# A change to a kernel

A Trainium2 kernel in raw Bass. Each change is traced through the code before it is run; then its result is given, and at the end why.

## The inputs

The reference program's inputs, by name, type and shape:

~~~text
x: float32 [12500, 64]
src: int32 [212500]
dst: int32 [212500]
edge_attr_32: float32 [212500, 32]
edge_type_200: int32 [212500]
L0_gnn_r: float32 [200, 64]
L0_gnn_W: float32 [64, 64]
L1_gnn_W1: float32 [64, 160]
L1_gnn_b1: float32 [64]
L1_gnn_W2: float32 [64, 64]
L1_gnn_b2: float32 [64]
L1_gnn_w_ih: float32 [192, 64]
L1_gnn_w_hh: float32 [192, 64]
L1_gnn_b_ih: float32 [192]
L1_gnn_b_hh: float32 [192]
L2_gnn_W1: float32 [64, 128]
L2_gnn_b1: float32 [128]
L2_gnn_W2: float32 [128, 64]
L2_gnn_b2: float32 [64]
L2_gnn_eps: float32 [1]
L3_gnn_W_l: float32 [64, 64]
L3_gnn_b_l: float32 [64]
L3_gnn_W_r: float32 [64, 64]
~~~

## The kernel

This version passes the check below. Parts that the changes do not touch are left out, as marked.

~~~python
from contextlib import ExitStack
import concourse.bass as bass
from concourse import mybir
ALU = mybir.AluOpType
ACT = mybir.ActivationFunctionType
AX_X = mybir.AxisListType.X
F32 = mybir.dt.float32
BF16 = mybir.dt.bfloat16
I32 = mybir.dt.int32
P = 128
N_NODES = 12500
N_EDGES = 212500
F = 64
EDGE_F = 32
HID = 128
J = 104
NP = J * P
JG = 4
GN = JG * P
GROUPS = J // JG
CHUNKS = 4
JC = J // CHUNKS
# ... lines 23 to 28 left out
EP = TILES * P
# ... lines 30 to 33 left out
EPS = 1e-5
# ... lines 35 to 38 left out
assert GROUPS % 2 == 0 and J % CHUNKS == 0 and PAD_NODE + P <= NP <= PACK * P and HALF <= P
def need(eng, sem, value):
    if not (isinstance(value, int) and value <= 0):
        eng.wait_ge(sem, value)
def first_then_loop(eng, n):
# ... lines 44 to 50 stand in the diff
            return c.enter_context(nc.sbuf_tensor(name, shape, dt))
        def psum(c, name, shape, dt=F32):
            return c.enter_context(nc.psum_tensor(name, shape, dt))
        def lasting_sem(name):
            return ctx.enter_context(nc.semaphore(name))
        stage_sems = []
        def sem(name):
            stage_sems.append(nc.alloc_semaphore(name=name))
            return stage_sems[-1]
# ... lines 60 to 66 left out
        h2_tab = nc.dram_tensor("h2_tab", [NP, F], F32).ap()
# ... lines 68 to 72 left out
        x_nm = sb(ctx, "x_nm", [P, J, F])
        h_nm = sb(ctx, "h_nm", [P, J, F])
        acc_t = sb(ctx, "acc_t", [P, NP])
# ... lines 76 to 81 left out
        rcnt = sb(ctx, "rcnt", [P, J])
# ... lines 83 to 86 left out
        ident = sb(ctx, "ident", [P, P])
        identb = sb(ctx, "identb", [P, P], BF16)
        iotab = sb(ctx, "iotab", [P, P], BF16)
        pidx = sb(ctx, "pidx", [P, 1])
        spare_row = sb(ctx, "spare_row", [P, 1])
        earlier = sb(ctx, "earlier", [P, P])
        zero_t = sb(ctx, "zero_t", [P, P])
# ... lines 94 to 102 stand in the diff
        b22_sb = sb(ctx, "b22_sb", [P, F])
        eps1 = sb(ctx, "eps1", [P, 1])
        wl3_sb = sb(ctx, "wl3_sb", [F, F])
        wr3_sb = sb(ctx, "wr3_sb", [F + 1, F])
        passed = lasting_sem("passed")
        def hold(eng, semaphore, value):
            if not (isinstance(value, int) and value <= 0):
                eng.wait_ge(semaphore, value)
                eng.sem_inc(passed, 1)
        slot_done = [[lasting_sem(f"slot_done{b}_{k}") for k in range(K)] for b in range(2)]
# ... lines 113 to 168 stand in the diff
        with ExitStack() as ph:
            norm = Norm(ph, 0, dinv)
            cols_i = sb(ph, "cols_i", [P, 2, TILES], I32)
            hi_b = sb(ph, "hi_b", [P, TILES], BF16)
            one_lo = sb(ph, "one_lo", [P, 2, P, K], BF16)
            one_hi = sb(ph, "one_hi", [P, 2, J, K], BF16)
            iota_k = sb(ph, "iota_k", [P, P, K], BF16)
# ... lines 176 to 182 stand in the diff
            rows = sb(ph, "rows", [1, 5, SUPERS])
            deg = sb(ph, "deg", [P, 3, J])
# ... lines 185 to 190 stand in the diff
            ranges_ready, ranges_turned, range_cols, ranges_spread = (
                sem("ranges_ready"), sem("ranges_turned"), sem("range_cols"), sem("ranges_spread"))
# ... lines 193 to 198 stand in the diff
                    sp.dma_start(cols_i[:, 0, :], src_cols).then_inc(ids_in, 16)
                    sp.dma_start(cols_i[:, 1, :], dst_cols).then_inc(ids_in, 16)
                    sp.dma_start(x_nm[:, :, :], by_node(x_in)).then_inc(x_loaded, 16)
                    sp.wait_ge(zeros_ready, 1)
                    for k in range(PARTS):
                        sp.dma_start(parts[k].rearrange("(p j) f -> p (j f)", p=P),
                                     acc_t[:, 0:(J + 1) * F]).then_inc(zeroed, 16)
# ... lines 206 to 208 left out
                def _(pool):
                    pool.iota(iota_i[:, :], [[1, P]], base=0, channel_multiplier=0).then_inc(iotas, 1)
                    pool.iota(pidx_i[:, :], [[1, 1]], base=0, channel_multiplier=1).then_inc(iotas, 1)
                    pool.memset(zero_b[:, :], 0.0).then_inc(zero_ready, 1)
                    pool.memset(zero_t[:, :], 0.0).then_inc(zero_ready, 1)
# ... lines 214 to 232 stand in the diff
                    def step(ins):
                        nonlocal n
                        n += 1
                        ins.then_inc(prep, 1)
# ... lines 237 to 242 left out
                    step(dve.tensor_copy(iota_k[:, :, :], iotab[:, :, None].to_broadcast([P, P, K])))
                    step(dve.tensor_scalar(ident[:, :], iotab[:, :], pidx[:, 0:1], None, ALU.is_equal))
                    step(dve.tensor_scalar(identb[:, :], iotab[:, :], pidx[:, 0:1], None, ALU.is_equal))
                    step(dve.tensor_scalar(earlier[:, :], iotab[:, :], pidx[:, 0:1], None, ALU.is_lt))
# ... lines 247 to 255 stand in the diff
                    step(dve.tensor_copy(dstf[:, 0:TILES], cols_i[:, 1, :]))
                    settled()
# ... lines 258 to 268 left out
                    dve.tensor_reduce(range_p[:, 0, :], by_step, AX_X, ALU.min).then_inc(ranges_ready, 1)
                    dve.tensor_reduce(range_p[:, 1, :], by_step, AX_X, ALU.max).then_inc(ranges_ready, 1)
# ... lines 271 to 331 left out
                def _(pe):
# ... lines 333 to 340 left out
                    pe.matmul(ps_deg[:, 0:J], identb[:, :], zero_b[:, 0:J], start=True, stop=False,
                              skip_group_check=True)
                    for i in first_then_loop(pe, HALF):
                        for b in range(2):
# ... lines 345 to 347 left out
                            for k in range(K):
                                last = pe.matmul(ps_deg[:, 0:J], one_lo[:, b, :, k], one_hi[:, b, :, k], start=False,
                                                 stop=False, skip_group_check=True)
                            last.then_inc(counted, 1)
                    pe.wait_ge(range_cols, 1)
                    for c in range(2):
                        for row, column in enumerate((0, 2, 3)):
                            last = pe.matmul(ps_b[:, row, c * P:c * P + HALF],
# ... lines 356 to 361 stand in the diff
        def window_parts(i, b, eng, table=meta):
            return window_parts_of(2 * i + b, eng, table)
        def before(eng, s):
            return eng.value_load(cumx[0:1, bass.ds(s, 1)], min_val=0, max_val=SUPERS * P)
        def further(eng, base, w):
            return nc.s_assert_within(base + (w + 1) * P, 0, BASE_MAX, skip_runtime_bounds_check_because=
                                      "windows end with the one that holds the greatest destination")
        end_stage()
        with ExitStack() as ph:
# ... lines 371 to 386 left out
            win_in = [sem(f"l0_win_in{b}") for b in range(2)]
            win_x, rel_f, rel_ready, dst_spread, src_spread = (
                sem(f"l0_{n}") for n in ("win_x", "rel_f", "rel_ready", "dst_spread", "src_spread"))
            hot_ready, same_ready, dup_ready, ndup_ready, small, at_ready = (
                sem(f"l0_{n}") for n in ("hot_ready", "same_ready", "dup_ready", "ndup_ready", "small", "at_ready"))
# ... lines 392 to 395 left out
            with nc.Block() as block:
# ... lines 397 to 469 left out
                def _(pe):
# ... lines 471 to 493 left out
                    for i in first_then_loop(pe, HALF):
                        for b in range(2):
# ... lines 496 to 521 left out
                            pe.matmul(ps_msg[:, b, K - 1, :], zero_t[:, :], u_win[:, b, :], start=False, stop=True,
                                      skip_group_check=True).then_inc(msg_done, 1)
# ... lines 524 to 560 left out
        with ExitStack() as ph:
# ... lines 562 to 570 left out
            HJ = J // 2
# ... lines 572 to 577 left out
                def _(sp):
                    for c in range(2):
                        for k in range(PARTS):
                            sp.dma_start(sums[k][:, c * HJ:(c + 1) * HJ, :],
                                         by_node(parts[k])[:, c * HJ:(c + 1) * HJ, :]).then_inc(part_in[k][c], 16)
                @block.gpsimd
                def _(pool):
                    for c in range(2):
                        for k in (2, 3):
                            pool.wait_ge(part_in[k][c], 16)
                        cc = slice(c * HJ, (c + 1) * HJ)
                        pool.tensor_tensor(sums[2][:, cc, :], sums[2][:, cc, :], sums[3][:, cc, :],
                                           ALU.add).then_inc(pairs_added, 1)
# ... lines 591 to 638 left out
                def _(act):
                    for i in first_then_loop(act, GROUPS // 2):
                        for b in range(2):
                            g = 2 * i + b
                            act.wait_ge(agg_turned, g + 1)
                            need(act, out_ready, g - 1)
                            nc.scalar.activation(agg_t[:, b, :, :], ps_at[:, b, 0:2, :], ACT.Copy).then_inc(agg_t_ready, 1)
            c3.close()
            norm = Norm(ph, 1, smalls_before=5 * CHUNKS)
            h_st = sb(ph, "h_st", [P, 2, JG, F])
            h_t = sb(ph, "h_t", [P, 2, 2, P])
            ab = sb(ph, "ab", [P, 2, 2, JG, F])
            ps_ht = psum(ph, "ps_ht", [P, 2, 4, P])
            ps_ab = psum(ph, "ps_ab", [P, 2, 2, 4 * F])
            staged, turned, turned_copied, ab_done, ab_copied = (
                sem(f"n1_{n}") for n in ("staged", "turned", "turned_copied", "ab_done", "ab_copied"))
# ... lines 655 to 668 left out
                def _(pool):
                    pool.wait_ge(normed, 2 * CHUNKS)
                    for i in first_then_loop(pool, GROUPS // 2):
                        for b in range(2):
                            g = 2 * i + b
                            hold(pool, turned, g - 1)
                            pool.tensor_copy(h_st[:, b, :, :], h_nm[:, bass.ds(g * JG, JG), :]).then_inc(staged, 1)
# ... lines 676 to 693 left out
                def _(act):
                    norm.activation(act)
                    for i in first_then_loop(act, GROUPS // 2):
                        for b in range(2):
                            g = 2 * i + b
                            act.wait_ge(turned, g + 1)
                            need(act, ab_done, g - 1)
                            nc.scalar.activation(h_t[:, b, :, :], ps_ht[:, b, 0:2, :], ACT.Copy).then_inc(turned_copied, 1)
# ... lines 702 to 730 left out
        with ExitStack() as ph:
# ... lines 732 to 749 left out
            iota_set, cleared, ones_ready, win_x, rel_f, rel_ready, dst_spread, hot_t_ready, hot_ready = (
# ... lines 751 to 754 left out
            pre_main, pre_done, pre_added, act_ready, seg_main, acc_done = (
                sem(f"l1_{n}") for n in ("pre_main", "pre_done", "pre_added", "act_ready", "seg_main", "acc_done"))
            with nc.Block() as block:
                @block.sync
                def _(sp):
                    for i in first_then_loop(sp, TURNS):
                        for r in range(RING):
# ... lines 762 to 767 left out
                            sp.dma_start(edge[:, r, :], edge_t[:, bass.ds(s * ST, ST)]).then_inc(edge_in[r], 16)
                            sp.dma_start(b_win[:, r, :], b_tab[bass.ds(base, P), :]).then_inc(win_in[r], 16)
                            with sp.If(more > 0):
                                seen = before(sp, s)
                                with sp.Fori(0, more) as w:
                                    hold(sp, pre_main, s + 1)
                                    hold(sp, prex_done, seen + w + 1)
                                    sp.dma_start(b_win[:, r, :],
                                                 b_tab[bass.ds(further(sp, base, w), P), :]).then_inc(win_x, 16)
                                    hold(sp, win_x, (seen + w + 1) * 16)
                @block.gpsimd
                def _(pool):
                    gather_rows(pool, idx, idx_in, a_tab, a_rows, landed, pre_added)
                @block.vector
                def _(dve):
                    def one_hots(b, offsets):
# ... lines 784 to 793 stand in the diff
                        dve.tensor_scalar(rel[:, b, :], dstf[:, bass.ds(s * K, K)], base_all[:, bass.ds(s, 1)], -1.0,
                                          ALU.subtract, ALU.max).then_inc(rel_f, 1)
                        dve.wait_ge(rel_f, s + 1)
                        dve.tensor_scalar(relb[:, b, :], rel[:, b, :], float(P), None, ALU.min).then_inc(rel_ready, 1)
                    def accumulate(b, s, base):
                        cols = acc_t[0:F + 1, bass.ds(base, P)]
                        need(dve, acc_done, s)
                        dve.wait_ge(seg_main, s + 1)
                        dve.tensor_tensor(cols, cols, ps_seg[0:F + 1, b, 0, :], ALU.add).then_inc(acc_done, 1)
# ... lines 803 to 865 left out
                def _(pe):
# ... lines 867 to 894 left out
                    for i in first_then_loop(pe, TURNS):
                        for r in range(RING):
# ... lines 897 to 932 left out
                            pe.matmul(ps_pre[:, b, K - 1, :], zero_t[:, :], b_win[:, r, :], start=False, stop=True,
                                      skip_group_check=True).then_inc(pre_done, 1)
# ... lines 935 to 938 left out
                def _(act):
                    act.wait_ge(ones_ready, 1)
                    for i in first_then_loop(act, TURNS):
                        for r in range(RING):
                            s = RING * i + r
                            b = r % 2
                            hold(act, pre_added, s + 1)
# ... lines 946 to 970 stand in the diff
                    sp.dma_start(cnt_tab.rearrange("(a j) p -> a (j p)", a=1), acc_t[F:F + 1, :]).then_inc(cnt_out, 16)
# ... lines 972 to 1085 stand in the diff
                rows_of = sb(ph, f"h_rows{layer}", [P, RING, K, F])
                rel = sb(ph, f"rel{layer}", [P, K])
                hot = sb(ph, f"hot{layer}", [P, 2, K, P])
                ps_seg = psum(ph, f"ps_seg{layer}", [P, 2, 4, P])
                ps_iota = psum(ph, f"ps_iota{layer}", [P, 4, P])
                idx_in = [sem(f"l{layer}_idx_in{r}") for r in range(RING)]
                landed = [sem(f"l{layer}_landed{r}") for r in range(RING)]
                cleared, iota_set, rel_ready, hot_ready, seg_main, seg_done, acc_done, segx_hot, segx_done = (
                    sem(f"l{layer}_{n}") for n in ("cleared", "iota_set", "rel_ready", "hot_ready", "seg_main",
                                                   "seg_done", "acc_done", "segx_hot", "segx_done"))
                with nc.Block() as block:
                    @block.sync
                    def _(sp):
                        load_indices(sp, idx, idx_in, landed)
                    @block.gpsimd
                    def _(pool):
                        gather_rows(pool, idx, idx_in, table, rows_of, landed, seg_done)
                    @block.vector
                    def _(dve):
# ... lines 1105 to 1108 left out
                        dve.memset(acc_t[0:F, :], 0.0).then_inc(cleared, 1)
                        dve.wait_ge(iota_set, 1)
                        dve.wait_ge(cleared, 1)
                        for i in first_then_loop(dve, TURNS):
                            for r in range(RING):
# ... lines 1114 to 1122 left out
                                cols = acc_t[0:F, bass.ds(base, P)]
# ... lines 1124 to 1165 left out
        with ExitStack() as ph:
            c6 = ExitStack()
            h_st = sb(c6, "h_st6", [P, 2, JG, F])
# ... lines 1169 to 1174 left out
            staged, turned, z_ready, hid_done, hid_ready, out_ready, upd_ready, x_done = (
                sem(f"n3_{n}") for n in ("staged", "turned", "z_ready", "hid_done", "hid_ready", "out_ready",
                                         "upd_ready", "x_done"))
            with nc.Block() as block:
                @block.gpsimd
                def _(pool):
                    for i in first_then_loop(pool, GROUPS // 2):
                        for b in range(2):
                            g = 2 * i + b
                            hold(pool, turned, g - 1)
                            pool.tensor_copy(h_st[:, b, :, :], h_nm[:, bass.ds(g * JG, JG), :]).then_inc(staged, 1)
                @block.tensor
                def _(pe):
                    def turn(b, g):
                        pe.wait_ge(staged, g + 1)
                        hold(pe, z_ready, g - 1)
                        for q in range(JG):
                            last = pe.transpose(ps_h[:, b, q * P:(q + 1) * P], h_st[:, b, q, :], ident[:, :])
                        last.then_inc(turned, 1)
# ... lines 1194 to 1220 left out
                def _(dve):
                    def finish(b, g):
                        cols = bass.ds(g * JG, JG)
                        dve.wait_ge(out_ready, g + 1)
                        dve.tensor_tensor(upd[:, b, :, :], ps_out[:, b, 0:JG, :],
                                          b22_sb[:, None, :].to_broadcast([P, JG, F]), ALU.add).then_inc(upd_ready, 1)
                        dve.wait_ge(upd_ready, g + 1)
                        dve.tensor_tensor(x_nm[:, cols, :], x_nm[:, cols, :], upd[:, b, :, :], ALU.add).then_inc(x_done, 1)
# ... lines 1229 to 1241 left out
            norm = Norm(ph, 3, smalls_before=13 * CHUNKS)
            with nc.Block() as block:
                @block.vector
                def _(dve):
                    norm.vector(dve)
                @block.scalar
                def _(act):
                    norm.activation(act)
                @block.sync
                def _(sp):
                    norm.store(sp, h3_tab, 2)
# ... lines 1253 to 1255 left out
        with ExitStack() as ph:
            h_st = sb(ph, "h_st7", [P, 2, JG, F])
            acc_st = sb(ph, "acc_st", [F, 2, GN])
            h_t = sb(ph, "h_t7", [F + 1, 2, GN])
# ... lines 1260 to 1263 left out
            ones_set, staged, acc_staged, turned, h_t_ready, l_done, r_done, meaned, summed, x_done, stored = (
                sem(f"n4_{n}") for n in ("ones_set", "staged", "acc_staged", "turned", "h_t_ready", "l_done", "r_done",
                                         "meaned", "summed", "x_done", "stored"))
            with nc.Block() as block:
# ... lines 1268 to 1300 left out
                def _(act):
                    for i in first_then_loop(act, GROUPS // 2):
                        for b in range(2):
                            g = 2 * i + b
                            act.wait_ge(turned, g + 1)
                            need(act, r_done, g - 1)
                            nc.scalar.activation(h_t[0:F, b, :], ps_h[:, b, :], ACT.Copy).then_inc(h_t_ready, 1)
                @block.vector
                def _(dve):
                    dve.memset(h_t[F:F + 1, :, :], 1.0).then_inc(ones_set, 1)
                    for i in first_then_loop(dve, GROUPS // 2):
                        for b in range(2):
                            g = 2 * i + b
                            cols = bass.ds(g * JG, JG)
# ... lines 1315 to 1320 left out
                            dve.tensor_tensor(lin[:, b, :, :], lin[:, b, :, :], ps_r[:, b, 0:JG, :],
                                              ALU.add).then_inc(summed, 1)
                            dve.wait_ge(summed, g + 1)
                            dve.scalar_tensor_tensor(out=x_nm[:, cols, :], in0=lin[:, b, :, :], scalar=0.0,
                                                     in1=x_nm[:, cols, :], op0=ALU.max, op1=ALU.add).then_inc(x_done, 1)
                @block.sync
                def _(sp):
                    for c in range(2):
                        cc = slice(c * (J // 2), (c + 1) * (J // 2))
                        sp.wait_ge(x_done, (c + 1) * GROUPS // 2)
                        sp.dma_start(by_node(out)[:, cc, :], x_nm[:, cc, :]).then_inc(stored, 16)
                    sp.wait_ge(stored, 32)
def _laid_out(v, np):
    def f32(shape):
        return np.zeros(shape, np.float32)
# ... lines 1336 to 1342 left out
    edge_t = f32((EDGE_F + 1, EP))
    edge_t[:EDGE_F, :N_EDGES] = v["edge_attr_32"].T
    edge_t[EDGE_F] = 1.0
    def twice(w):
        a = f32((2 * F, 2 * F))
        a[:F, :F] = w
# ... lines 1349 to 1358 stand in the diff
        "src_cols": ids["src"].T,
        "dst_cols": ids["dst"].T,
        "edge_t": edge_t,
# ... lines 1362 to 1371 stand in the diff
        "b22": v["L2_gnn_b2"][None],
        "eps_in": v["L2_gnn_eps"][None],
        "wl3": v["L3_gnn_W_l"].T,
        "wr3b": np.concatenate([v["L3_gnn_W_r"].T, v["L3_gnn_b_l"][None]], 0),
# ... lines 1376 to 1389 left out
~~~

## The check

Each version is built for the chip and then run in the instruction-level simulator with its race detector on. The run must end, and the outputs must be finite and agree with the reference within bounds. A version can fail by a data race, a semaphore race, a deadlock, NaN or inf, wrong values, a read of memory that it has not written, or a refusal by the build. The simulator fills memory that was never written with NaN and refuses most reads of bytes that still belong to an earlier tile.

## Change 1, to the kernel above

~~~diff
--- before.py
+++ after.py
@@ -44,7 +44,7 @@
     yield 0
     with eng.Fori(1, n) as i:
         yield i
-def gnn_kernel(nc, x_in, src_steps, src_cols, dst_cols, edge_t, w0bd, w1ab, w1c, w2b, wgate, bih, bhh,
+def gnn_kernel(nc, x_in, src_steps, src_cols, dst_cols, edge_t, w0bd, w1ab, w1c, w2x, wihx, whx,
                w21, b21, w22, b22, eps_in, wl3, wr3b, out):
     with ExitStack() as ctx:
         def sb(c, name, shape, dt=F32):
@@ -94,9 +94,8 @@
         w0_sb = sb(ctx, "w0_sb", [P, P])
         w1ab_sb = sb(ctx, "w1ab_sb", [P, 2 * P])
         w1c_sb = sb(ctx, "w1c_sb", [EDGE_F + 1, F])
-        w2_sb = sb(ctx, "w2_sb", [F + 1, F])
-        wg_sb = sb(ctx, "wg_sb", [P, 4 * F])
-        bg_sb = sb(ctx, "bg_sb", [P, 4 * F])
+        whx_sb = sb(ctx, "whx_sb", [P, 2, 3 * F])
+        wc_sb = sb(ctx, "wc_sb", [F + 2, 4 * F])
         w21_sb = sb(ctx, "w21_sb", [F, HID])
         b21_sb = sb(ctx, "b21_sb", [HID, 1])
         w22_sb = sb(ctx, "w22_sb", [HID, F])
@@ -113,56 +112,58 @@
         (centered, squared, var_ready, rooted, normed, table_stored, ln_small) = (
             lasting_sem(n) for n in ("centered", "squared", "var_ready", "rooted", "normed", "table_stored", "ln_small"))
         class Norm:
-            def __init__(self, c, turn, scale=None, smalls_before=0):
+            def __init__(self, c, turn, scale=None, smalls_before=0, bounds=None):
                 self.sq = sb(c, f"sq_{turn}", [P, J, F])
                 self.st = sb(c, f"st_{turn}", [P, 5, J])
                 self.scale = scale
                 self.chunks_before = turn * CHUNKS
-                self.smalls_before = smalls_before
+                self.smalls = smalls_before
+                bounds = bounds or [c * JC for c in range(CHUNKS + 1)]
+                self.chunks = [slice(bounds[c], bounds[c + 1]) for c in range(CHUNKS)]
+            def small(self, dve, ins):
+                ins.then_inc(ln_small, 1)
+                self.smalls += 1
+                dve.wait_ge(ln_small, self.smalls)
+            def center(self, dve, c):
+                st, cc = self.st, self.chunks[c]
+                width = cc.stop - cc.start
+                self.small(dve, dve.tensor_reduce(st[:, 0, cc], x_nm[:, cc, :], AX_X, ALU.add))
+                self.small(dve, dve.tensor_scalar(st[:, 1, cc], st[:, 0, cc], -1.0 / F, None, ALU.mult))
+                dve.tensor_tensor(h_nm[:, cc, :], x_nm[:, cc, :], st[:, 1, cc, None].to_broadcast([P, width, F]),
+                                  ALU.add).then_inc(centered, 1)
+            def variance(self, dve, c):
+                st, cc = self.st, self.chunks[c]
+                dve.wait_ge(squared, self.chunks_before + c + 1)
+                self.small(dve, dve.tensor_reduce(st[:, 2, cc], self.sq[:, cc, :], AX_X, ALU.add))
+                dve.tensor_scalar(st[:, 3, cc], st[:, 2, cc], 1.0 / F, EPS, ALU.mult, ALU.add).then_inc(var_ready, 1)
+            def rescale(self, dve, c):
+                st, cc = self.st, self.chunks[c]
+                width = cc.stop - cc.start
+                dve.wait_ge(rooted, self.chunks_before + c + 1)
+                self.small(dve, dve.reciprocal(st[:, 1, cc], st[:, 4, cc]))
+                if self.scale is not None:
+                    self.small(dve, dve.tensor_tensor(st[:, 1, cc], st[:, 1, cc], self.scale[:, cc], ALU.mult))
+                dve.scalar_tensor_tensor(out=h_nm[:, cc, :], in0=h_nm[:, cc, :], scalar=0.0,
+                                         in1=st[:, 1, cc, None].to_broadcast([P, width, F]), op0=ALU.max,
+                                         op1=ALU.mult).then_inc(normed, 1)
             def vector(self, dve):
-                st, before, n = self.st, self.chunks_before, self.smalls_before
-                parts_of = [slice(c * JC, (c + 1) * JC) for c in range(CHUNKS)]
-                for c, cc in enumerate(parts_of):
-                    dve.tensor_reduce(st[:, 0, cc], x_nm[:, cc, :], AX_X, ALU.add).then_inc(ln_small, 1)
-                    n += 1
-                    dve.wait_ge(ln_small, n)
-                    dve.tensor_scalar(st[:, 1, cc], st[:, 0, cc], -1.0 / F, None, ALU.mult).then_inc(ln_small, 1)
-                    n += 1
-                    dve.wait_ge(ln_small, n)
-                    dve.tensor_tensor(h_nm[:, cc, :], x_nm[:, cc, :], st[:, 1, cc, None].to_broadcast([P, JC, F]),
-                                      ALU.add).then_inc(centered, 1)
-                for c, cc in enumerate(parts_of):
-                    dve.wait_ge(squared, before + c + 1)
-                    dve.tensor_reduce(st[:, 2, cc], self.sq[:, cc, :], AX_X, ALU.add).then_inc(ln_small, 1)
-                    n += 1
-                    dve.wait_ge(ln_small, n)
-                    dve.tensor_scalar(st[:, 3, cc], st[:, 2, cc], 1.0 / F, EPS, ALU.mult,
-                                      ALU.add).then_inc(var_ready, 1)
-                for c, cc in enumerate(parts_of):
-                    dve.wait_ge(rooted, before + c + 1)
-                    dve.reciprocal(st[:, 1, cc], st[:, 4, cc]).then_inc(ln_small, 1)
-                    n += 1
-                    dve.wait_ge(ln_small, n)
-                    if self.scale is not None:
-                        dve.tensor_tensor(st[:, 1, cc], st[:, 1, cc], self.scale[:, cc], ALU.mult).then_inc(ln_small, 1)
-                        n += 1
-                        dve.wait_ge(ln_small, n)
-                    dve.scalar_tensor_tensor(out=h_nm[:, cc, :], in0=h_nm[:, cc, :], scalar=0.0,
-                                             in1=st[:, 1, cc, None].to_broadcast([P, JC, F]), op0=ALU.max,
-                                             op1=ALU.mult).then_inc(normed, 1)
+                for part in (self.center, self.variance, self.rescale):
+                    for c in range(CHUNKS):
+                        part(dve, c)
+            def square(self, act, c):
+                cc = self.chunks[c]
+                act.wait_ge(centered, self.chunks_before + c + 1)
+                nc.scalar.activation(self.sq[:, cc, :], h_nm[:, cc, :], ACT.Square).then_inc(squared, 1)
+            def root(self, act, c):
+                cc = self.chunks[c]
+                act.wait_ge(var_ready, self.chunks_before + c + 1)
+                nc.scalar.activation(self.st[:, 4, cc], self.st[:, 3, cc], ACT.Sqrt).then_inc(rooted, 1)
             def activation(self, act):
-                before = self.chunks_before
-                for c in range(CHUNKS):
-                    cc = slice(c * JC, (c + 1) * JC)
-                    act.wait_ge(centered, before + c + 1)
-                    nc.scalar.activation(self.sq[:, cc, :], h_nm[:, cc, :], ACT.Square).then_inc(squared, 1)
-                for c in range(CHUNKS):
-                    cc = slice(c * JC, (c + 1) * JC)
-                    act.wait_ge(var_ready, before + c + 1)
-                    nc.scalar.activation(self.st[:, 4, cc], self.st[:, 3, cc], ACT.Sqrt).then_inc(rooted, 1)
+                for part in (self.square, self.root):
+                    for c in range(CHUNKS):
+                        part(act, c)
             def store(self, sp, table, stored_before):
-                for c in range(CHUNKS):
-                    cc = slice(c * JC, (c + 1) * JC)
+                for c, cc in enumerate(self.chunks):
                     sp.wait_ge(normed, self.chunks_before + c + 1)
                     sp.dma_start(by_node(table)[:, cc, :], h_nm[:, cc, :]).then_inc(table_stored, 16)
                 sp.wait_ge(table_stored, 16 * CHUNKS * (stored_before + 1))
@@ -176,7 +177,8 @@
             iota_i = sb(ph, "iota_i", [P, P], I32)
             pidx_i = sb(ph, "pidx_i", [P, 1], I32)
             zero_b = sb(ph, "zero_b", [P, J], BF16)
-            bias_i = sb(ph, "bias_i", [P, 3 * F])
+            w2x_sb = sb(ph, "w2x_sb", [F + 2, F + 2])
+            wihx_sb = sb(ph, "wihx_sb", [F + 2, 4 * F])
             range_p = sb(ph, "range_p", [P, 2, SUPERS])
             range_c = sb(ph, "range_c", [HALF, 2, 4])
             more_i = sb(ph, "more_i", [HALF, 2, 2], I32)
@@ -185,6 +187,7 @@
             ps_deg = psum(ph, "ps_deg", [P, 512])
             ps_t = psum(ph, "ps_t", [P, 4, P])
             ps_b = psum(ph, "ps_b", [P, 3, 2 * P])
+            ps_wc = psum(ph, "ps_wc", [P, 512])
             ids_in, x_loaded, w_loaded, biases_in = sem("ids_in"), sem("x_loaded"), sem("w_loaded"), sem("biases_in")
             iotas, zeros_ready, zeroed, idents = sem("iotas"), sem("zeros_ready"), sem("zeroed"), sem("idents")
             prep = sem("prep")
@@ -193,6 +196,7 @@
             los, his, counted = sem("los"), sem("his"), sem("counted")
             zero_ready, codes_ready, deg_ready, deg_rooted = (
                 sem("zero_ready"), sem("codes_ready"), sem("deg_ready"), sem("deg_rooted"))
+            b2_negated, gate_folded, gate_kept = sem("b2_negated"), sem("gate_folded"), sem("gate_kept")
             with nc.Block() as block:
                 @block.sync
                 def _(sp):
@@ -214,19 +218,20 @@
                     pool.memset(acc_t[:, 0:(J + 1) * F], 0.0).then_inc(zeros_ready, 1)
                 @block.scalar
                 def _(act):
-                    loads = ((w0_sb, w0bd), (w1ab_sb, w1ab), (w1c_sb, w1c), (w2_sb, w2b), (wg_sb, wgate),
+                    loads = ((w0_sb, w0bd), (w1ab_sb, w1ab), (w1c_sb, w1c), (w2x_sb, w2x), (wihx_sb, wihx), (whx_sb, whx),
                              (w21_sb, w21), (b21_sb, b21), (w22_sb, w22), (wl3_sb, wl3), (wr3_sb, wr3b))
                     for tile, source in loads:
-                        act.dma_start(tile[:, :], source).then_inc(w_loaded, 16)
+                        act.dma_start(tile[...], source).then_inc(w_loaded, 16)
                     act.dma_start(b22_sb[:, :], b22.to_broadcast([P, F])).then_inc(w_loaded, 16)
-                    act.dma_start(bias_i[:, :], bih.to_broadcast([P, 3 * F])).then_inc(biases_in, 16)
-                    act.dma_start(bg_sb[:, 0:2 * F], bhh[:, 0:2 * F].to_broadcast([P, 2 * F])).then_inc(biases_in, 16)
-                    act.dma_start(bg_sb[:, 3 * F:4 * F], bhh[:, 2 * F:3 * F].to_broadcast([P, F])).then_inc(biases_in, 16)
                     act.dma_start(eps1[:, :], eps_in.to_broadcast([P, 1])).then_inc(biases_in, 16)
                     act.wait_ge(w_loaded, 16 * (len(loads) + 1))
+                    nc.scalar.activation(w2x_sb[0:F, F + 1:F + 2], w2x_sb[0:F, F:F + 1], ACT.Copy,
+                                         scale=-1.0).then_inc(b2_negated, 1)
                     act.wait_ge(deg_ready, 1)
                     nc.scalar.activation(deg[:, 2, :], deg[:, 0, :], ACT.Sqrt).then_inc(deg_rooted, 1)
                     norm.activation(act)
+                    act.wait_ge(gate_folded, 1)
+                    nc.scalar.activation(wc_sb[:, :], ps_wc[0:F + 2, 0:4 * F], ACT.Copy).then_inc(gate_kept, 1)
                 @block.vector
                 def _(dve):
                     n = 0
@@ -247,9 +252,7 @@
                     step(dve.tensor_scalar(spare_row[:, :], pidx[:, :], float(NP), None, ALU.add))
                     settled()
                     dve.sem_inc(idents, 1)
-                    dve.wait_ge(biases_in, 64)
-                    step(dve.tensor_tensor(bg_sb[:, 0:2 * F], bg_sb[:, 0:2 * F], bias_i[:, 0:2 * F], ALU.add))
-                    step(dve.tensor_copy(bg_sb[:, 2 * F:3 * F], bias_i[:, 2 * F:3 * F]))
+                    dve.wait_ge(biases_in, 16)
                     step(dve.tensor_scalar(eps1[:, :], eps1[:, :], 1.0, None, ALU.add))
                     dve.wait_ge(ids_in, 32)
                     step(dve.tensor_copy(srcf[:, :], cols_i[:, 0, :]))
@@ -356,6 +359,9 @@
                                              range_c[:, c, column:column + 1].to_broadcast([HALF, P]),
                                              ident[0:HALF, 0:HALF], start=True, stop=True)
                     last.then_inc(ranges_spread, 1)
+                    pe.wait_ge(b2_negated, 1)
+                    pe.matmul(ps_wc[0:F + 2, 0:4 * F], w2x_sb[:, :], wihx_sb[:, :], start=True,
+                              stop=True).then_inc(gate_folded, 1)
         def window_parts_of(s, eng, table=meta):
             word = eng.value_load(table[0:1, bass.ds(s, 1)], min_val=0, max_val=BASE_MAX * PACK + PACK - 1)
             return word // PACK, word % PACK
@@ -784,10 +790,11 @@
                         return dve.tensor_tensor(hot[:, b, :, :], ps_iota[:, 0:1, :].to_broadcast([P, K, P]),
                                                  offsets[:, :, None].to_broadcast([P, K, P]), ALU.is_equal)
                     dve.tensor_copy(ps_iota[:, 0, :], iotab[:, :]).then_inc(iota_set, 1)
-                    dve.memset(acc_t[:, :], 0.0).then_inc(cleared, 1)
+                    dve.memset(acc_t[0:F, :], 0.0).then_inc(cleared, 1)
+                    dve.memset(acc_t[F:F + 2, :], 1.0).then_inc(cleared, 1)
                     dve.memset(act_rows[:, :, :, :], 1.0).then_inc(ones_ready, 1)
                     dve.wait_ge(iota_set, 1)
-                    dve.wait_ge(cleared, 1)
+                    dve.wait_ge(cleared, 2)
                     def relate(b, s):
                         need(dve, dst_spread, s - 1)
                         need(dve, hot_ready, s - 1)
@@ -946,25 +953,24 @@
                             nc.scalar.activation(act_rows[:, b, :, 0:F], pre[:, b, :, :], ACT.Relu).then_inc(act_ready, 1)
         end_stage()
         with ExitStack() as ph:
-            c5 = ExitStack()
-            h_st = sb(c5, "h_st5", [P, 2, JG, F])
-            acc_st = sb(c5, "acc_st5", [F + 1, 2, GN])
-            ha_t = sb(c5, "ha_t", [P, 2, GN])
-            gates = sb(c5, "gates", [P, 2, JG, 4 * F])
-            rz = sb(c5, "rz", [P, 2, JG, 2 * F])
-            cand = sb(c5, "cand", [P, 2, JG, F])
-            new = sb(c5, "new", [P, 2, JG, F])
-            mix = sb(c5, "mix", [P, 2, JG, F])
-            cnt_j = sb(c5, "cnt_j", [J, P])
-            cnt_n = sb(c5, "cnt_n", [P, J])
-            ps_ha = psum(c5, "ps_ha", [P, 2, GN])
-            ps_g = psum(c5, "ps_g", [P, 2, JG, 4 * F])
-            ps_c = psum(c5, "ps_c", [P, 512])
+            GBUF = 3
+            HBUF = 2
+            ends = (8, 15, 21, GROUPS)
+            norm = Norm(ph, 2, smalls_before=9 * CHUNKS, bounds=[0] + [e * JG for e in ends])
+            h_t = sb(ph, "h_t5", [P, HBUF, 2, P])
+            rz = sb(ph, "rz", [P, GBUF, JG, 2 * F])
+            cand = sb(ph, "cand", [P, GBUF, JG, F])
+            new = sb(ph, "new", [P, GBUF, JG, F])
+            mix = sb(ph, "mix", [P, GBUF, JG, F])
+            cnt_j = sb(ph, "cnt_j", [J, P])
+            cnt_n = sb(ph, "cnt_n", [P, J])
+            ps_g = psum(ph, "ps_g", [P, GBUF, JG, 4 * F])
+            ps_ht = psum(ph, "ps_ht5", [P, HBUF, 4, P])
             cnt_out, cnt_back, cnt_turned, cnt_copied, cnt_max = (
                 sem(f"n2_{n}") for n in ("cnt_out", "cnt_back", "cnt_turned", "cnt_copied", "cnt_max"))
-            acc_staged, staged, ha_done, ha_copied, g_done, g_biased, rz_ready, rh, pre_n, n_ready, d1, d2, d3, x_done = (
-                sem(f"n2_{n}") for n in ("acc_staged", "staged", "ha_done", "ha_copied", "g_done", "g_biased", "rz_ready", "rh",
-                                         "pre_n", "n_ready", "d1", "d2", "d3", "x_done"))
+            h_turned, h_t_ready, g_done, rz_ready, rh, pre_n, n_ready, d1, d2, d3, x_done = (
+                sem(f"n2_{n}") for n in ("h_turned", "h_t_ready", "g_done", "rz_ready", "rh", "pre_n", "n_ready", "d1",
+                                         "d2", "d3", "x_done"))
             with nc.Block() as block:
                 @block.sync
                 def _(sp):
@@ -972,114 +978,119 @@
                     sp.wait_ge(cnt_out, 16)
                     sp.dma_start(cnt_j[:, :], cnt_tab).then_inc(cnt_back, 16)
                     sp.wait_ge(cnt_back, 16)
+                    norm.store(sp, h2_tab, 1)
+                @block.tensor
+                def _(pe):
+                    def turn(g):
+                        if g >= HBUF:
+                            pe.wait_ge(h_t_ready, g - HBUF + 1)
+                        for q in range(2):
+                            j = g * JG + 2 * q
+                            last = pe.transpose(ps_ht[:, g % HBUF, q, :],
+                                                h_nm[:, j:j + 2, :].rearrange("p a f -> p (a f)"), ident[:, :])
+                        last.then_inc(h_turned, 1)
+                    turn(0)
+                    for g in range(GROUPS):
+                        if g + 1 < GROUPS:
+                            turn(g + 1)
+                        pe.wait_ge(h_t_ready, g + 1)
+                        if g >= GBUF:
+                            pe.wait_ge(pre_n, g - GBUF + 1)
+                        for q in range(JG):
+                            j = g * JG + q
+                            pe.matmul(ps_g[:, g % GBUF, q, :], acc_t[0:F + 2, j * P:(j + 1) * P], wc_sb[:, :],
+                                      start=True, stop=False, skip_group_check=True)
+                            last = pe.matmul(ps_g[:, g % GBUF, q, 0:3 * F], h_t[:, g % HBUF, q // 2, :],
+                                             whx_sb[:, q % 2, :], start=False, stop=True, skip_group_check=True)
+                        last.then_inc(g_done, 1)
+                    pe.wait_ge(cnt_back, 16)
+                    pe.transpose(ps_ht[:, 0, 2, 0:J], cnt_j[:, :], ident[0:J, 0:J]).then_inc(cnt_turned, 1)
+                @block.scalar
+                def _(act):
+                    def keep_turned(g):
+                        act.wait_ge(h_turned, g + 1)
+                        if g >= HBUF:
+                            act.wait_ge(g_done, g - HBUF + 1)
+                        nc.scalar.activation(h_t[:, g % HBUF, :, :], ps_ht[:, g % HBUF, 0:2, :],
+                                             ACT.Copy).then_inc(h_t_ready, 1)
+                    def tanh(g):
+                        act.wait_ge(pre_n, g + 1)
+                        if g >= GBUF:
+                            act.wait_ge(d3, g - GBUF + 1)
+                        nc.scalar.activation(new[:, g % GBUF, :, :], cand[:, g % GBUF, :, :],
+                                             ACT.Tanh).then_inc(n_ready, 1)
+                    keep_turned(0)
+                    keep_turned(1)
+                    for g in range(GROUPS):
+                        act.wait_ge(g_done, g + 1)
+                        if g >= GBUF:
+                            act.wait_ge(d2, g - GBUF + 1)
+                        nc.scalar.activation(rz[:, g % GBUF, :, :], ps_g[:, g % GBUF, :, 0:2 * F],
+                                             ACT.Sigmoid).then_inc(rz_ready, 1)
+                        if g + 2 < GROUPS:
+                            keep_turned(g + 2)
+                        if g >= 1:
+                            tanh(g - 1)
+                        for c, end in enumerate(ends[:-1]):
+                            if g == end + 2:
+                                norm.square(act, c)
+                            if g == end + 3:
+                                norm.root(act, c)
+                    tanh(GROUPS - 1)
+                    norm.square(act, CHUNKS - 1)
+                    norm.root(act, CHUNKS - 1)
+                    act.wait_ge(cnt_turned, 1)
+                    nc.scalar.activation(cnt_n[:, :], ps_ht[:, 0, 2, 0:J], ACT.Copy).then_inc(cnt_copied, 1)
                 @block.gpsimd
                 def _(pool):
-                    def blend(b, g):
-                        cols = bass.ds(g * JG, JG)
+                    for g in range(GROUPS):
+                        cols = slice(g * JG, (g + 1) * JG)
+                        b = g % GBUF
                         pool.wait_ge(n_ready, g + 1)
-                        need(pool, x_done, g - 1)
-                        pool.tensor_tensor(mix[:, b, :, :], h_st[:, b, :, :], new[:, b, :, :], ALU.subtract).then_inc(d1, 1)
+                        if g >= GBUF:
+                            pool.wait_ge(x_done, g - GBUF + 1)
+                        pool.tensor_tensor(mix[:, b, :, :], h_nm[:, cols, :], new[:, b, :, :], ALU.subtract).then_inc(d1, 1)
                         pool.wait_ge(d1, g + 1)
                         pool.tensor_tensor(mix[:, b, :, :], mix[:, b, :, :], rz[:, b, :, F:2 * F], ALU.mult).then_inc(d2, 1)
-                    for i in first_then_loop(pool, GROUPS // 2):
-                        for b in range(2):
-                            g = 2 * i + b
-                            hold(pool, ha_done, g - 1)
-                            hold(pool, d1, g - 1)
-                            pool.tensor_copy(h_st[:, b, :, :], h_nm[:, bass.ds(g * JG, JG), :]).then_inc(staged, 1)
-                            if not (isinstance(g, int) and g == 0):
-                                blend(1 - b, g - 1)
-                    blend(1, GROUPS - 1)
-                @block.tensor
-                def _(pe):
-                    pe.wait_ge(cnt_back, 16)
-                    pe.transpose(ps_c[:, 0:J], cnt_j[:, :], ident[0:J, 0:J]).then_inc(cnt_turned, 1)
-                    def gate_sums(b, g):
-                        pe.wait_ge(ha_copied, g + 1)
-                        need(pe, g_biased, g - 1)
-                        for q in range(JG):
-                            last = pe.matmul(ps_g[:, b, q, :], ha_t[:, b, q * P:(q + 1) * P], wg_sb[:, :],
-                                             start=True, stop=True)
-                        last.then_inc(g_done, 1)
-                    for i in first_then_loop(pe, GROUPS // 2):
-                        for b in range(2):
-                            g = 2 * i + b
-                            pe.wait_ge(staged, g + 1)
-                            hold(pe, ha_copied, g - 1)
-                            for q in range(JG):
-                                pe.transpose(ps_ha[0:F, b, q * P:(q + 1) * P], h_st[:, b, q, :], ident[:, :])
-                            pe.wait_ge(acc_staged, g + 1)
-                            pe.matmul(ps_ha[F:2 * F, b, :], w2_sb[:, :], acc_st[:, b, :],
-                                      start=True, stop=True).then_inc(ha_done, 1)
-                            if not (isinstance(g, int) and g == 0):
-                                gate_sums(1 - b, g - 1)
-                    gate_sums(1, GROUPS - 1)
-                @block.scalar
-                def _(act):
-                    def gate_functions(b, g):
-                        act.wait_ge(g_biased, g + 1)
-                        need(act, d2, g - 1)
-                        nc.scalar.activation(rz[:, b, :, :], gates[:, b, :, 0:2 * F], ACT.Sigmoid).then_inc(rz_ready, 1)
-                        act.wait_ge(pre_n, g + 1)
-                        need(act, d3, g - 1)
-                        nc.scalar.activation(new[:, b, :, :], cand[:, b, :, :], ACT.Tanh).then_inc(n_ready, 1)
-                    act.wait_ge(cnt_turned, 1)
-                    nc.scalar.activation(cnt_n[:, :], ps_c[:, 0:J], ACT.Copy).then_inc(cnt_copied, 1)
-                    for i in first_then_loop(act, GROUPS // 2):
-                        for b in range(2):
-                            g = 2 * i + b
-                            hold(act, ha_done, g - 1)
-                            nc.scalar.activation(acc_st[:, b, :], acc_t[0:F + 1, bass.ds(g * GN, GN)],
-                                                 ACT.Copy).then_inc(acc_staged, 1)
-                            act.wait_ge(ha_done, g + 1)
-                            need(act, g_done, g - 1)
-                            nc.scalar.activation(ha_t[:, b, :], ps_ha[:, b, :], ACT.Copy).then_inc(ha_copied, 1)
-                            if not (isinstance(g, int) and g == 0):
-                                gate_functions(1 - b, g - 1)
-                    gate_functions(1, GROUPS - 1)
+                        pool.wait_ge(d2, g + 1)
+                        pool.tensor_tensor(mix[:, b, :, :], mix[:, b, :, :], new[:, b, :, :], ALU.add).then_inc(d3, 1)
                 @block.vector
                 def _(dve):
+                    def update(g):
+                        cols = slice(g * JG, (g + 1) * JG)
+                        dve.wait_ge(d3, g + 1)
+                        dve.tensor_tensor(x_nm[:, cols, :], x_nm[:, cols, :], mix[:, g % GBUF, :, :],
+                                          ALU.add).then_inc(x_done, 1)
+                    for g in range(GROUPS):
+                        b = g % GBUF
+                        dve.wait_ge(rz_ready, g + 1)
+                        if g >= GBUF:
+                            dve.wait_ge(n_ready, g - GBUF + 1)
+                        dve.tensor_tensor(cand[:, b, :, :], rz[:, b, :, 0:F], ps_g[:, b, :, 2 * F:3 * F],
+                                          ALU.mult).then_inc(rh, 1)
+                        dve.wait_ge(rh, g + 1)
+                        dve.tensor_tensor(cand[:, b, :, :], cand[:, b, :, :], ps_g[:, b, :, 3 * F:4 * F],
+                                          ALU.add).then_inc(pre_n, 1)
+                        if g >= 2:
+                            update(g - 2)
+                        for c, end in enumerate(ends[:-1]):
+                            if g == end + 1:
+                                dve.wait_ge(x_done, end)
+                                norm.center(dve, c)
+                            if g == end + 3:
+                                norm.variance(dve, c)
+                            if g == end + 4:
+                                norm.rescale(dve, c)
+                    update(GROUPS - 2)
+                    update(GROUPS - 1)
+                    dve.wait_ge(x_done, GROUPS)
+                    norm.center(dve, CHUNKS - 1)
+                    norm.variance(dve, CHUNKS - 1)
+                    norm.rescale(dve, CHUNKS - 1)
                     dve.wait_ge(cnt_copied, 1)
-                    dve.tensor_scalar(rcnt[:, :], cnt_n[:, :], 1.0, None, ALU.max).then_inc(cnt_max, 1)
+                    dve.tensor_scalar(rcnt[:, :], cnt_n[:, :], -1.0, 1.0, ALU.add, ALU.max).then_inc(cnt_max, 1)
                     dve.wait_ge(cnt_max, 1)
                     dve.reciprocal(rcnt[:, :], rcnt[:, :]).then_inc(cnt_max, 1)
-                    def finish(b, g):
-                        cols = bass.ds(g * JG, JG)
-                        dve.wait_ge(d2, g + 1)
-                        dve.tensor_tensor(mix[:, b, :, :], mix[:, b, :, :], new[:, b, :, :], ALU.add).then_inc(d3, 1)
-                        dve.wait_ge(d3, g + 1)
-                        dve.tensor_tensor(x_nm[:, cols, :], x_nm[:, cols, :], mix[:, b, :, :], ALU.add).then_inc(x_done, 1)
-                    for i in first_then_loop(dve, GROUPS // 2):
-                        for b in range(2):
-                            g = 2 * i + b
-                            dve.wait_ge(g_done, g + 1)
-                            need(dve, pre_n, g - 1)
-                            need(dve, rz_ready, g - 1)
-                            dve.tensor_tensor(gates[:, b, :, :], ps_g[:, b, :, :],
-                                              bg_sb[:, None, :].to_broadcast([P, JG, 4 * F]), ALU.add).then_inc(g_biased, 1)
-                            if not (isinstance(g, int) and g == 0):
-                                finish(1 - b, g - 1)
-                            dve.wait_ge(rz_ready, g + 1)
-                            need(dve, n_ready, g - 1)
-                            dve.tensor_tensor(cand[:, b, :, :], rz[:, b, :, 0:F], gates[:, b, :, 3 * F:4 * F],
-                                              ALU.mult).then_inc(rh, 1)
-                            dve.wait_ge(rh, g + 1)
-                            dve.tensor_tensor(cand[:, b, :, :], cand[:, b, :, :], gates[:, b, :, 2 * F:3 * F],
-                                              ALU.add).then_inc(pre_n, 1)
-                    finish(1, GROUPS - 1)
-                    dve.wait_ge(x_done, GROUPS)
-            c5.close()
-            norm = Norm(ph, 2, smalls_before=9 * CHUNKS)
-            with nc.Block() as block:
-                @block.vector
-                def _(dve):
-                    norm.vector(dve)
-                @block.scalar
-                def _(act):
-                    norm.activation(act)
-                @block.sync
-                def _(sp):
-                    norm.store(sp, h2_tab, 1)
         def edge_sums(layer, table):
             with ExitStack() as ph:
                 idx = sb(ph, f"idx{layer}", [P, RING, K], I32)
@@ -1349,10 +1360,19 @@
         a[F:, F:] = w
         return a
     w1, wih, whh = v["L1_gnn_W1"], v["L1_gnn_w_ih"], v["L1_gnn_w_hh"]
-    gate = f32((2 * F, 4 * F))
-    gate[:F, :2 * F] = whh[:2 * F].T
-    gate[:F, 3 * F:] = whh[2 * F:].T
-    gate[F:, :3 * F] = wih.T
+    w2x = f32((F + 2, F + 2))
+    w2x[:F, :F] = v["L1_gnn_W2"]
+    w2x[:F, F] = v["L1_gnn_b2"]
+    w2x[F:, F + 1] = 1.0
+    wihx = f32((F + 2, 4 * F))
+    wihx[:F, :2 * F] = wih[:2 * F].T
+    wihx[:F, 3 * F:] = wih[2 * F:].T
+    wihx[F, :2 * F] = v["L1_gnn_b_ih"][:2 * F]
+    wihx[F, 3 * F:] = v["L1_gnn_b_ih"][2 * F:]
+    wihx[F + 1, :3 * F] = v["L1_gnn_b_hh"]
+    whx = f32((2 * F, 2, 3 * F))
+    whx[:F, 0] = whh.T
+    whx[F:, 1] = whh.T
     return {
         "x_in": x,
         "src_steps": ids["src"].reshape(SUPERS, K, P).transpose(0, 2, 1),
@@ -1362,10 +1382,9 @@
         "w0bd": twice(v["L0_gnn_W"]),
         "w1ab": np.concatenate([twice(w1[:, :F].T), twice(w1[:, F:2 * F].T)], 1),
         "w1c": np.concatenate([w1[:, 2 * F:].T, v["L1_gnn_b1"][None]], 0),
-        "w2b": np.concatenate([v["L1_gnn_W2"].T, v["L1_gnn_b2"][None]], 0),
-        "wgate": gate,
-        "bih": v["L1_gnn_b_ih"][None],
-        "bhh": v["L1_gnn_b_hh"][None],
+        "w2x": w2x,
+        "wihx": wihx,
+        "whx": whx,
         "w21": v["L2_gnn_W1"],
         "b21": v["L2_gnn_b1"][:, None],
         "w22": v["L2_gnn_W2"],
~~~

### Trace

1. Diff, in order.
- Signature: `w2b, wgate, bih, bhh` become `w2x, wihx, whx`.
- Lasting tiles: `w2_sb`, `wg_sb`, `bg_sb` (2304 B) go; `whx_sb` (1536 B) and `wc_sb` (1024 B) arrive.
- `Norm`: split into `center`, `variance`, `rescale`, `square`, `root`, with uneven `bounds` and a running `self.smalls`.
- Phase 0: `bias_i` goes; `w2x_sb`, `wihx_sb`, PSUM `ps_wc` and three semaphores arrive; 11 loads; `biases_in` 64 to 16.
- Layer 1: `acc_t` memset split, `cleared` 1 to 2.
- n2: GRU rewritten, unrolled, `GBUF`=3, `HBUF`=2, norm 2 merged into it.
- Host: new weight arrays.

2. Algebra. `pe.matmul(ps_wc[0:F + 2, 0:4 * F], w2x_sb[:, :], wihx_sb[:, :]...)` gives Wc = w2x.T @ wihx. Rows 0..63 are W2 folded into w_ih. Row F is b2·w_ih, since column F has b2 in rows 0..63 and zero below. Column F+1 holds -b2 and two ones, so row F+1 is -b2·w_ih + b_ih + b_hh. With `acc_t` row F = count+1 and row F+1 = 1, the sum is W2·acc + b2·count through w_ih, plus both biases. The one cancels.

3. Column order: was the candidate swapped? Columns 2F:3F get b_hh and, from `whx`, the hidden part; 3F:4F get the input part. DVE multiplies r by 2F:3F and adds 3F:4F, which is right. In the old code the two blocks stood the other way round, consistently.

4. Hidden term. A transpose of `h_nm[:, j:j + 2, :]` puts node column j on partitions 0..63 and j+1 on 64..127. `whx[:F, 0]` and `whx[F:, 1]` select with zeros elsewhere; `q // 2`, `q % 2` match. K=128 for this matmul and K=66 for the first, both starting at partition 0.

5. Count. `cnt_tab` now carries count+1, and `tensor_scalar(..., -1.0, 1.0, ALU.add, ALU.max)` gives max(count,1). This agrees with the former value.

6. Phase 0 loads. ACT waits 16*(11+1)=192 for all of `w_loaded`, then writes column F+1 of `w2x_sb`, then `b2_negated`. PE waits for that, so `w2x_sb` and `wihx_sb` are both landed. `biases_in` has one DMA left, 16, matching the wait. `gate_folded` precedes the copy into `wc_sb`, whose 66×256 area is exactly written.

7. Can ACT hang on `gate_folded`? ACT takes it after the whole of `norm.activation`. PE reaches the fold after `range_cols` and `b2_negated`; the latter is given early by ACT. No printed line makes PE wait on something later in ACT.

8. PSUM of phase 0: `ps_deg` 2 KiB, `ps_t` 2 KiB, `ps_b` 3072 B, `ps_wc` 2 KiB. Does `ps_wc` share a bank with `ps_b` row 2? If the allocator packs bytes, `ps_wc` begins at 7 KiB and its used 1 KiB ends at 8 KiB, legal for one matmul but in the bank of row 2. The fold follows `ranges_spread` without waiting for the readers of `ps_b`, whose lines are left out. The Trainium skill's PSUM page makes a PE write against another engine's read in one bank and quadrant a collision. If allocation is by bank, it vanishes. The printed lines settle neither, so this remains a risk.

9. `acc_t`: rows 0..63 zero, 64..65 one, `cleared` reaches 2 from DVE alone before the wait ends. `accumulate` adds to 0:F+1, so row F+1 stays 1. Rows 66 up lose their memset; the new matmuls read only 0:F+2.

10. n2 PSUM: `ps_g` 3*4*256*4 = 12 KiB, `ps_ht` 4 KiB, in all 16 KiB, exactly eight banks. Each `ps_g` slot is two whole banks, each `ps_ht` slot one. Two q groups share a bank: q=0 starts and accumulates before q=1's start clears the bits. The Trainium skill's PSUM page has a first matmul clear bits, not data, so q=0's finished sums survive.

11. First trips. PE: turn(0), turn(1), waits `h_t_ready` 1, matmuls of 0. ACT: keep_turned(0), (1), sigmoid(0), keep_turned(2) needing `h_turned` 3 from PE's g=1 and `g_done` 1. PE's g=1 needs turn(2) with `h_t_ready` 1, then 2. Both advance.

12. Slot reuse at g=10. PE waits `pre_n` 8, so DVE has read slot g=7 and, through `rz_ready`, ACT has too. Sigmoid waits `d2` 8: Pool has read `rz` of 7, and DVE's read precedes through `pre_n`. Tanh(9) waits `d3` 7, covering Pool's reads of `new` for 6. DVE waits `n_ready` 8 before rewriting `cand`. Pool waits `x_done` 8, so update(7) has read `mix`. Each counter covers its old occupant.

13. Interleaved norm. `ends`=(8,15,21,26), bounds 0,32,60,84,104. DVE centers chunk 0 at g=9 after update(7), `x_done` 8. Is h_nm still being read there? `x_done` follows `d3`, hence Pool's subtract, and through `n_ready`, `pre_n`, `rz_ready`, `g_done`, `h_turned` the transposes of groups 0..7. The chain orders the overwrite; later reads use other columns.

14. Cycle at chunk 0: ACT's square at g=10 needs DVE's g=9, which needs `rz_ready` 10 from ACT's g=9. ACT's root at g=11 needs DVE's variance at g=11, which needs `rz_ready` 12, sent before the root. DVE's rescale at g=12 needs that root, and its `rz_ready` 13 follows. For chunk 2: center 22, square 23, variance and root 24, rescale 25, the last trip. All calls occur. Chunk 3 runs after update(25), with ACT's tail in the same order.

15. Counters: `chunks_before`=8, with `centered`, `squared`, `var_ready`, `rooted`, `normed` each ascending by chunk. `smalls` starts at 36 (20+16) and grows four per chunk to 52 = 13*CHUNKS, which norm 3 expects. Each `small` waits for its own increment.

16. Count tail. PE writes `ps_ht[:, 0, 2, 0:J]` after having waited `h_t_ready` 26, so ACT's last reads of slot 0 are complete. ACT then reads on `cnt_turned`.

17. Operands: DVE takes one PSUM input per instruction, Pool only SBUF, PE outputs fp32 of at most 256 columns. Phase 0 grows by 776 B. `tile[...]` stands in for `[:, :]` so that `whx_sb`'s three dims fit.

18. Weighing: the riskiest new access is center's overwrite of `h_nm` amid the GRU, closed by `dve.wait_ge(x_done, end)`. The one open matter is whether `ps_wc` shares `ps_b`'s bank, which would be a data race. No certain fault was found; the forecast is a pass.

Verdict before the run: it passes the check (chance of passing: 77 in 100).

### Result

The version passed the check.

## Why change 1 passed

A near version failed with a data race:

~~~text
PsumBankConflict: PSUM bank conflict (core 0): Activation READ(ps_ht5) and the earlier PE WRITE(ps_ht5) both use PSUM bank 6, partitions 0-31, and nothing orders them: the earlier instruction is PE instruction #17451 and engine Activation is only synchronized with PE instructions through #17442.
Prior Instruction I-6300 :  PE Matmult wait:S[n2_cnt_back]>=16 out=[dt.float32@ps_ht5_set+256:[[1024, 128], [1, 104]]] in=[dt.float32@ident_set:[[128, 104], [1, 104]], dt.float32@cnt_j_set:[[128, 104], [1, 128]]] start_tensor_calc=True stop_tensor_calc=True is_transpose=True tile_size=(128, 128) tile_position=(0, 0)  update:S[n2_cnt_turned]++1
[cut]
~~~

From that version to this one (the hunks that bear on the fault; 2 others are left out):

~~~diff
--- before.py
+++ after.py
@@ -956,5 +956,4 @@
             GBUF = 3
             HBUF = 2
-            CNT_AT = GROUPS // 2
             ends = (8, 15, 21, GROUPS)
             norm = Norm(ph, 2, smalls_before=9 * CHUNKS, bounds=[0] + [e * JG for e in ends])
@@ -1005,7 +1004,6 @@
                                              whx_sb[:, q % 2, :], start=False, stop=True, skip_group_check=True)
                         last.then_inc(g_done, 1)
-                        if g == CNT_AT:
-                            pe.wait_ge(cnt_back, 16)
-                            pe.transpose(ps_ht[:, 0, 2, 0:J], cnt_j[:, :], ident[0:J, 0:J]).then_inc(cnt_turned, 1)
+                    pe.wait_ge(cnt_back, 16)
+                    pe.transpose(ps_ht[:, 0, 2, 0:J], cnt_j[:, :], ident[0:J, 0:J]).then_inc(cnt_turned, 1)
                 @block.scalar
                 def _(act):
@@ -1034,15 +1032,14 @@
                         if g >= 1:
                             tanh(g - 1)
-                        if g == CNT_AT + 1:
-                            act.wait_ge(cnt_turned, 1)
-                            nc.scalar.activation(cnt_n[:, :], ps_ht[:, 0, 2, 0:J], ACT.Copy).then_inc(cnt_copied, 1)
                         for c, end in enumerate(ends[:-1]):
+                            if g == end + 2:
+                                norm.square(act, c)
                             if g == end + 3:
-                                norm.square(act, c)
-                            if g == end + 4:
                                 norm.root(act, c)
                     tanh(GROUPS - 1)
                     norm.square(act, CHUNKS - 1)
                     norm.root(act, CHUNKS - 1)
+                    act.wait_ge(cnt_turned, 1)
+                    nc.scalar.activation(cnt_n[:, :], ps_ht[:, 0, 2, 0:J], ACT.Copy).then_inc(cnt_copied, 1)
                 @block.gpsimd
                 def _(pool):
~~~

The delicate place is the count transpose into `ps_ht[:, 0, 2, 0:J]`. It uses other columns than the group transposes, but the same bank as slot 0. `ps_g` fills banks 0 to 5, so slot 0 is bank 6, the bank in the message.

In the near version the transpose stood inside the loop at `g == CNT_AT`, which is 13. There `turn(14)` had already filled slot 0, and PE's furthest wait on ACT's copies was `h_t_ready` 14, which covers copies up to `keep_turned(13)`. ACT's read in `keep_turned(14)` waits only `h_turned` 15 and `g_done` 13. The instruction numbers fit: #17442 as the end of `turn(14)`, eight matmuls, then #17451. The reading instruction is cut, so this pair is likely, not named.

Here the transpose follows the loop. Its last trip ran `pe.wait_ge(h_t_ready, g + 1)` with 26, so all group copies are complete. The only later ACT read of the slot waits `cnt_turned`.

The deciding rule, in the message and in the Trainium skill's PSUM page alike, goes by bank and 32-partition quadrant, not by column.

On a chip. No chip run of this version is shown, and a pass in the simulator leaves that open.

The trace in hindsight. Step 16 decided it: PE writes the count "after having waited `h_t_ready` 26", which is exactly the order the near version lacked. Step 8 left open whether `ps_wc` shares a bank with `ps_b` row 2; the simulator reported no conflict, which shows that no race was found there but not which bank `ps_wc` is in. Steps 7 and 8 leaned on left-out lines of phase 0. Step 18 named center's overwrite of `h_nm` as riskiest; step 13 orders it, and step 14 shows that the interleaving does not deadlock.

To carry over. When a side result borrows spare columns of a double-buffered PSUM slot, check that its PE write waits for the other engine's last read of that whole bank, not just for its own columns. Moving it into the loop needs that check anew.
